# A change to a kernel

A Trainium2 kernel in raw Bass. Each change is traced through the code before it is run; then its result is given, and at the end why.

## The inputs

From the reference program:

~~~python
kernel_name = 'mk_conv_attn_hybrid_d2_conv_nhwc256_r4_432037'
~~~

The reference program's inputs, by name, type and shape:

~~~text
x: float32 [4, 16, 16, 64]
L0_conv_offset_w: float32 [3, 3, 64, 27]
L0_conv_offset_b: float32 [1, 1, 1, 27]
L0_conv_dcn_weight: float32 [64, 64, 3, 3]
L1_attn_w_qkv: float32 [768, 64]
L1_attn_w_out: float32 [64, 256]
L1_attn_b_out: float32 [64]
L1_attn_w1: float32 [256, 64]
L1_attn_wv: float32 [256, 64]
L1_attn_w2: float32 [64, 256]
L1_attn_ln1_g: float32 [64]
L1_attn_ln1_b: float32 [64]
L1_attn_ln2_g: float32 [64]
L1_attn_ln2_b: float32 [64]
L1_ffn_U_i: float32 [64, 64]
L1_ffn_V_i: float32 [64, 64]
L1_ffn_b_i: float32 [64]
L1_ffn_U_f: float32 [64, 64]
L1_ffn_V_f: float32 [64, 64]
L1_ffn_b_f: float32 [64]
L1_ffn_U_c: float32 [64, 64]
L1_ffn_V_c: float32 [64, 64]
L1_ffn_b_c: float32 [64]
L1_ffn_U_o: float32 [64, 64]
L1_ffn_V_o: float32 [64, 64]
L1_ffn_b_o: float32 [64]
~~~

## The kernel

This version passes the check below. Parts that the changes do not touch are left out, as marked.

~~~python
from contextlib import ExitStack
import numpy as np
import concourse.bass as bass
from concourse import mybir
F32 = mybir.dt.float32
BF16 = mybir.dt.bfloat16
ALU = mybir.AluOpType
ACT = mybir.ActivationFunctionType
AX = mybir.AxisListType
P = 128
B, SIDE, C = 4, 16, 64
N = SIDE * SIDE
TAPS = 9
OFFS = 3 * TAPS
OFFS2 = 2 * OFFS
ZC = TAPS * C // 2
HALVES = N // P
NHEADS, HD = 8, 32
HG = NHEADS * HD // P
HPG = NHEADS // HG
DFF = 256
FT = DFF // P
TT = 32
NT = N // TT
STEPS = TT
HC = C // 2
RING = 2 * STEPS
HATS_AT = 3
BATCH = 3
TOKENS_AT = (4, 7, 10)
CHANNELS_AT = (5, 8, 11)
KEYS_AT = (4, 7, 10)
VALUES_AT = (6, 9)
SLOTS = 2 * BATCH
TURNS = 3
UNIT_RING = 4
FIRST = -9
EXP_SHIFT = 20.0
HEADS = (11, 19)
FIRST_TILE_FROM = 18
PROJECT = 18
SUMMED = 21
WIDEN = 20
GELU = 20
PROJECTED = 19
GATED = 22
PRODUCT = 23
NARROW = 24
NARROWED = 26
STATS = (21, 26, 28)
AGGR = (22, 26, 29)
CENTRED = (24, 27)
SCALED = (25, 28, 30)
CELL_INPUT = 30
CELL_READY = 31
LEAD = 32
OUT_LAG = 2
GN_EPS = LN_EPS = 1e-5
COLS_LOAD = 4608
COLS_GROUPS = 4096
NS_STEP = 780
NS_FILL = 54
MOST = 3 * 512
COLS_EARLY = 512
NS_SCORES, NS_TURN, NS_WEIGH, NS_QUERIES = 570, 300, 320, 580
NS_PROJECT, NS_WIDEN, NS_NARROW, NS_INPUT, NS_PRELOAD, NS_STATES = 430, 545, 420, 140, 600, 210
K_ID, K_PAIR = 0, P
K_BASE = K_PAIR + P
K_GRID = K_BASE + HALVES * TAPS * 2
K_MASK = K_GRID + SIDE
K_END = K_MASK
CW_OW, CW_OB = 0, TAPS * OFFS2
CW_END = CW_OB + 1
AW_QKV, AW_OUT, AW_W1, AW_WV = 0, 768, 768 + HG * C, 768 + HG * C + DFF
AW_W2 = AW_WV + DFF
AW_BO = AW_W2 + FT * C
AW_END = AW_BO + 1
LW_V, LW_U, LW_END = 0, 3 * C, 6 * C
VEC_BO, VEC_G1, VEC_B1, VEC_G2, VEC_B2 = range(5)
def hybrid_kernel(nc, x_fm2, x_fm, conv_w, dcn_w, attn_w, lstm_w, vecs, consts, out):
    ctx = ExitStack()
    with ctx:
        def sb(name, shape, dt=F32):
            return ctx.enter_context(nc.sbuf_tensor(name, shape, dt))
        def bank(name):
            return ctx.enter_context(nc.psum_tensor(name, [P, 512], F32))
        def sem(name):
            return ctx.enter_context(nc.semaphore(name))
        X2 = sb("X2", [P, 2, N])
        X = sb("X", [C, B, N])
        CW = sb("CW", [P, CW_END])
        DW = sb("DW", [P, 2, TAPS * C])
        AW = sb("AW", [P, AW_END])
        LW = sb("LW", [C + 1, LW_END])
        VEC = sb("VEC", [P, 5, C])
        K = sb("K", [P, K_END])
# ... lines 97 to 99 left out
        grid = K[:, K_GRID:K_GRID + SIDE]
        OW = CW[:, CW_OW:CW_OB].rearrange("p (t o) -> p t o", t=TAPS)
        OB = CW[0:OFFS2, CW_OB:CW_OB + 1]
        gstat = sb("gstat", [P, 2, 6])
        gmv = sb("gmv", [P, 2, 2])
        gsq = sb("gsq", [P, 2, 1])
        gme = sb("gme", [P, 2, 2])
        gvar = sb("gvar", [P, 2, 1])
        grs = sb("grs", [P, 2, 1])
        XN = sb("XN", [P, 2, SIDE + 2, SIDE + 2])
        XC = sb("XC", [P, 2, N])
        OM = sb("OM", [OFFS2, 2, N])
        POS = sb("POS", [P, 2, B, TAPS, HALVES])
        MK = sb("MK", [P, B, TAPS, HALVES])
        HAT = sb("HAT", [P, 2, B, TAPS, HALVES, SIDE])
        A = sb("A", [P, SLOTS, HALVES, N])
        AT = sb("AT", [P, SLOTS, 2, HALVES, P])
        Z = sb("Z", [P, 2, B, TAPS, C])
        T0F = sb("T0F", [C, B, N])
        T0 = sb("T0", [P, NT, C])
        st0 = sb("st0", [P, B, HALVES, 6])
        mv0 = sb("mv0", [P, B, HALVES, 2])
        rs0 = sb("rs0", [P, B, HALVES])
        T0T = sb("T0T", [P, B, HALVES, C])
        YT = sb("YT", [P, B, HALVES, 2, C])
        Y = sb("Y", [P, NT, C])
        YB = sb("YB", [P, NT, C])
        TB = sb("TB", [P, NT, C])
        YF = sb("YF", [P, B, N])
        KF = sb("KF", [P, HG, B, N])
        V = sb("V", [P, B, HALVES, NHEADS * HD])
        QS = sb("QS", [P, HG, B, TT])
        nmax = sb("nmax", [P, UNIT_RING])
        rinv = sb("rinv", [P, UNIT_RING])
        E = sb("E", [P, UNIT_RING, N])
        ET = sb("ET", [P, 2, HALVES, P])
        O = sb("O", [P, HG, TT, B])
        AY = sb("AY", [P, P])
        R1 = sb("R1", [P, C])
        R2 = sb("R2", [P, C])
        X1 = sb("X1", [P, C])
        GE = sb("GE", [P, FT, P])
        FF = sb("FF", [P, FT, P])
        st = sb("st", [P, 3, 6])
        mv = sb("mv", [P, 3, 2])
        rs = sb("rs", [P, 3, 1])
        half_neg = sb("half_neg", [P, NT])
        T1 = sb("T1", [P, NT, C])
        LN3 = sb("LN3", [P, C])
        XT = sb("XT", [C + 1, NT, TT, B])
        VW = sb("VW", [P, 3, C])
        UW = sb("UW", [C + 1, 3, C])
        H = sb("H", [P, RING, B])
        SU = sb("SU", [C, B, 3])
        TO = sb("TO", [C, B])
        OUT = sb("OUT", [P, 2, C])
        FB = sb("FB", [P, 512], BF16)
# ... lines 157 to 161 left out
        b_x, b_y, b_k = banks[3], banks[6], banks[7]
        b_c0, b_c1, b_cs, b_s0, b_s1, b_et, b_pv, b_t = banks
        b_cell = [b_c0, b_c1]
        b_s = [b_s0, b_s1]
        b_s_first = [b_s1, b_c1, b_et]
        b_et_first, b_pv_first, b_pv_last = b_cs, b_c0, b_et
        CS = b_cs[C:P, 0:3 * B].rearrange("p (b q) -> p b q", q=3)
        TC = b_cs[C:P, 3 * B:4 * B]
        GT = b_cs[0:C, 0:3 * B].rearrange("p (b q) -> p b q", q=3)
        ld_x, ld_x1, ld_cw, ld_dw, ld_aw, ld_lw, ld_k, ld_v, zeroed, fb_zero, cs_zero = (sem(n) for n in (
            "ld_x", "ld_x1", "ld_cw", "ld_dw", "ld_aw", "ld_lw", "ld_k", "ld_v", "zeroed", "fb_zero", "cs_zero"))
        v_link = sem("v_link")
        p_link = sem("p_link")
        gn_sent, gn_avg, gn_var, gn_rs, xn_done, xc_done = (sem(n) for n in (
            "gn_sent", "gn_avg", "gn_var", "gn_rs", "xn_done", "xc_done"))
        om_mm, om_low, om_sb, omt_done, mask_act, dist, hat_abs, hat_act = (sem(n) for n in (
# ... lines 178 to 180 left out
        t0_mm, t0_sb, ln0_st, ln0_mv, ln0_rs, y_done, yt_mm, yf_done = (sem(n) for n in (
            "t0_mm", "t0_sb", "ln0_st", "ln0_mv", "ln0_rs", "y_done", "yt_mm", "yf_done"))
        t0_moved, y_moved, e_first = sem("t0_moved"), sem("y_moved"), sem("e_first")
        k_mm, k_sb, v_mm, v_sb, yb_done = (sem(n) for n in ("k_mm", "k_sb", "v_mm", "v_sb", "yb_done"))
        q_mm, q_done, s_mm, s_max, e_done, e_inv, e_norm, et_mm, et_sb, pv_mm, o_done = (sem(n) for n in (
            "q_mm", "q_done", "s_mm", "s_max", "e_done", "e_inv", "e_norm", "et_mm", "et_sb", "pv_mm", "o_done"))
        yf_mm, o_early = sem("yf_mm"), sem("o_early")
        y_mm, r_done, ay_done, h_mm, ge_done, ff_done, ff_mm, t_mv, t_rs, t1_done, ln3_done, xt_mm, xt_done = (
            sem(n) for n in ("y_mm", "r_done", "ay_done", "h_mm", "ge_done", "ff_done", "ff_mm", "t_mv",
                             "t_rs", "t1_done", "ln3_done", "xt_mm", "xt_done"))
        centred, x1_done = sem("centred"), sem("x1_done")
        s_neg, gated = sem("s_neg"), sem("gated")
        st_done = sem("st_done")
        tp_link = sem("tp_link")
        lw_done, ig_mm, o_mm, gates, o_gate, u_done, cell, tanh_c, h_done = (sem(n) for n in (
            "lw_done", "ig_mm", "o_mm", "gates", "o_gate", "u_done", "cell", "tanh_c", "h_done"))
        out_mm, out_add, stored = (sem(n) for n in ("out_mm", "out_add", "stored"))
        block = ctx.enter_context(nc.Block())
        GROUPS = [(b, k) for b in range(B) for k in range(TAPS)]
        UNITS = [(hg, b) for hg in range(HG) for b in range(B)]
        NU = len(UNITS)
        LAST = NT * STEPS
        def start(m):
            return m * STEPS - LEAD
        def at(g):
            return [(m, g - start(m)) for m in range(NT) if (FIRST if m else FIRST_TILE_FROM) <= g - start(m) < LEAD]
        def leaving(g):
            m, o = divmod(g - OUT_LAG, STEPS)
            return m - 1 if o == 0 and 1 <= m <= NT else None
        SCORES_AT = [-3] + [2 * u - 1 for u in range(1, NU)]
        EXP_AT = [2 * u for u in range(NU)]
        SUM_AT = [2 * u + 1 for u in range(NU)]
        TURN_AT = [2 * u + 2 for u in range(NU)]
        TURNED_AT = [2 * u + 3 for u in range(NU)]
        WEIGH_AT = [2 * u + 4 for u in range(NU)]
        def queries_at(m):
            return -6 if m == 1 else -9
        EVERY = range(start(0) + FIRST_TILE_FROM, LAST + OUT_LAG + 2)
        def unit(m, u):
            return UNITS[u] if m else (u % HG, u // HG)
        def score_bank(m, u):
            return b_s[u % 2] if m else b_s_first[u % 3]
        def sum_of(m, u):
            return score_bank(m, u)[:, N:N + 1]
        def normalised_on_pool(n):
            return n if n <= NU - 2 else max(NU, n) - 2
        def queries_ready(m):
            return B + m
        def gate_out(m, gate, rows, cols):
            half, place = ((0, 0), (0, P), (C, 0))[gate]
            return b_cell[m % 2][half + rows.start:half + rows.stop, place + cols.start:place + cols.stop]
        @block.sync
        def _(sp):
            sp.dma_start(X2[:], x_fm2).then_inc(ld_x, 16)
            sp.dma_start(CW[:], conv_w).then_inc(ld_cw, 16)
            sp.dma_start(DW[:], dcn_w).then_inc(ld_dw, 16)
            sp.dma_start(AW[:], attn_w).then_inc(ld_aw, 16)
            sp.dma_start(VEC[:], vecs.rearrange("(o v) c -> o v c", o=1).to_broadcast([P, 5, C])).then_inc(ld_v, 16)
            for b in range(B):
                sp.wait_ge(t0_sb, b + 1)
                for q in range(P // TT):
                    sp.dma_start(T0[b:P:B, q::P // TT, :], T0T[TT * q:TT * (q + 1), b, :, :]).then_inc(t0_moved, 16)
                sp.wait_ge(y_done, b + 1)
                for q in range(P // TT):
                    sp.dma_start(Y[b:P:B, q::P // TT, :], YT[TT * q:TT * (q + 1), b, :, 0, :]).then_inc(y_moved, 16)
            for m in range(NT):
                sp.wait_ge(out_add, m + 1)
                if m >= 1:
                    sp.wait_ge(stored, 16 * m)
                sp.dma_start(out[m], OUT[:, m % 2, :]).then_inc(stored, 16)
            sp.wait_ge(stored, NT * 16)
        @block.gpsimd
        def _(pool):
            def link(ins, n=[0]):
                n[0] += 1
                ins.then_inc(p_link, 1)
                pool.wait_ge(p_link, n[0])
            nc.gpsimd.memset(XN[:], 0.0).then_inc(zeroed, 1)
            nc.gpsimd.memset(half_neg[:], -0.5).then_inc(zeroed, 1)
            nc.gpsimd.memset(H[:], 0.0).then_inc(zeroed, 1)
            nc.gpsimd.memset(VW[:], 0.0).then_inc(zeroed, 1)
            nc.gpsimd.memset(XT[:], 1.0).then_inc(zeroed, 1)
            nc.gpsimd.memset(SU[:], 1.0).then_inc(zeroed, 1)
            nc.gpsimd.memset(AY[:], 0.0).then_inc(zeroed, 1)
            pool.wait_ge(gn_var, 1)
            link(nc.gpsimd.tensor_scalar(gvar[:], gvar[:], GN_EPS, None, ALU.add))
            nc.gpsimd.tensor_tensor(grs[:, :, 0], gvar[:, :, 0], half_neg[:, 0:2], ALU.pow).then_inc(gn_rs, 1)
            pool.wait_ge(ld_lw, 16)
            for g, s in ((0, 0.5), (1, 1.0), (2, 0.5)):
                nc.gpsimd.tensor_scalar(VW[0:C, g, :], LW[0:C, LW_V + C * g:LW_V + C * (g + 1)], 0.5 * s, None,
                                        ALU.mult).then_inc(lw_done, 1)
                nc.gpsimd.tensor_scalar(UW[:, g, :], LW[:, LW_U + C * g:LW_U + C * (g + 1)], s, None,
                                        ALU.mult).then_inc(lw_done, 1)
            def first_root(b):
                pool.wait_ge(ln0_mv, b + 1)
                link(nc.gpsimd.tensor_scalar(rs0[:, b, :], mv0[:, b, :, 1], LN_EPS, None, ALU.add))
                nc.gpsimd.tensor_tensor(rs0[:, b, :], rs0[:, b, :], half_neg[:, 0:HALVES], ALU.pow).then_inc(ln0_rs, 1)
            def residuals():
                pool.wait_ge(ld_v, 16)
                pool.wait_ge(y_moved, 16 * B * P // TT)
                nc.gpsimd.tensor_tensor(YB[:], Y[:], VEC[:, VEC_BO:VEC_BO + 1, :].to_broadcast([P, NT, C]),
                                        ALU.add).then_inc(yb_done, 1)
                pool.wait_ge(t0_moved, 16 * B * P // TT)
                nc.gpsimd.tensor_tensor(TB[:], T0[:], VEC[:, VEC_B2:VEC_B2 + 1, :].to_broadcast([P, NT, C]),
                                        ALU.add).then_inc(yb_done, 1)
            def inverse_root(m, j):
                i = 3 * m + j + 1
                pool.wait_ge(t_mv, i)
                nc.gpsimd.tensor_scalar(rs[:, j, :], mv[:, j, 1:2], LN_EPS, None, ALU.add).then_inc(tp_link, 1)
                pool.wait_ge(tp_link, i)
                nc.gpsimd.tensor_tensor(rs[:, j, :], rs[:, j, :], half_neg[:, 0:1], ALU.pow).then_inc(t_rs, 1)
            def normalised(m, u):
                i = NU * m + u
                pool.wait_ge(e_inv, i + 1)
                r = i % UNIT_RING
                nc.gpsimd.tensor_scalar(E[:, r, :], E[:, r, :], rinv[:, r:r + 1], 1.0, ALU.mult, ALU.mult
                                        ).then_inc(e_norm, 1)
            for b in range(B):
                first_root(b)
            for u in range(NU - 2):
                normalised(0, u)
            residuals()
            for g in EVERY:
                for m, o in at(g):
                    if m > 0 and o in SUM_AT:
                        normalised(m, SUM_AT.index(o))
                    if o in AGGR:
                        inverse_root(m, AGGR.index(o))
        @block.tensor
        def _(pe):
            def fill(cols, idle):
                while cols >= 128:
                    n = min(cols, 512)
                    nc.tensor.matmul(idle[:, 0:n], FB[:, 0:P], FB[:, 0:n], start=True, stop=True)
                    cols -= n
# ... lines 316 to 382 left out
            def channels(b):
                pe.wait_ge(y_done, b + 1)
                for h in range(HALVES):
                    mm = nc.tensor.transpose(b_x[:, P * h:P * (h + 1)], YT[:, b, h, :, :].rearrange("p d c -> p (d c)"),
                                             ident)
                mm.then_inc(yt_mm, 1)
            def keys_queries(b):
                pe.wait_ge(ld_aw, 16)
                pe.wait_ge(yf_done, b + 1)
                if b == 0:
                    pe.wait_ge(z_sb, 4 * B)
                else:
                    pe.wait_ge(v_sb, 2 * b)
                for hg in range(HG):
                    r = slice(C * hg, C * (hg + 1))
                    nc.tensor.matmul((b_y, b_k)[hg][:, 0:N], AW[r, AW_QKV + 256 + P * hg:AW_QKV + 256 + P * (hg + 1)],
                                     YF[r, b, :], start=True, stop=True).then_inc(k_mm, 1)
                for hg in range(HG):
                    if b == B - 1:
                        mm = nc.tensor.matmul(b_x[:, TT * hg:TT * (hg + 1)], AW[0:C, AW_QKV + P * hg:AW_QKV + P * (hg + 1)],
                                              YF[0:C, b, 0:TT], start=True, stop=True)
                    else:
                        r = slice(C * hg, C * (hg + 1))
                        mm = nc.tensor.matmul((b_y, b_k)[hg][:, N:N + TT], AW[r, AW_QKV + P * hg:AW_QKV + P * (hg + 1)],
                                              YF[r, b, 0:TT], start=True, stop=True)
                mm.then_inc(q_mm, 1)
            def values(b):
                pe.wait_ge(k_sb, 2 * (b + 1))
                pe.wait_ge(q_done, b + 1)
                for h in range(HALVES):
                    r = slice(C * h, C * (h + 1))
                    mm = nc.tensor.matmul((b_y, b_k)[h][:, 0:256], YF[r, b, P * h:P * (h + 1)],
                                          AW[r, AW_QKV + 512:AW_QKV + 768], start=True, stop=True)
                mm.then_inc(v_mm, 1)
# ... lines 417 to 423 left out
            def scores(m, u):
                hg, b = unit(m, u)
                i = NU * m + u
                if m == 0:
                    pe.wait_ge(k_sb, 2 * (b + 1))
                    pe.wait_ge(q_done, b + 1)
                elif u == 0:
                    pe.wait_ge(q_done, queries_ready(m))
                if i == 0:
                    pe.wait_ge(t0f_done, 2 * (B - 1))
                elif i == 1:
                    pe.wait_ge(at_sb, len(GROUPS))
                elif i == 2:
                    pe.wait_ge(t0f_done, 2 * B)
                elif m == 0:
                    pe.wait_ge(e_inv, i - 2)
                else:
                    pe.wait_ge(e_inv, i - 1)
                for h in range(HPG):
                    r = slice(HD * h, HD * (h + 1))
                    mm = nc.tensor.matmul(score_bank(m, u)[r, 0:N], QS[r, hg, b, :], KF[r, hg, b, :], start=True, stop=True)
                mm.then_inc(s_mm, 1)
            def turn_probs(m, u):
                i = NU * m + u
                if m >= 1 and u == 0:
                    pe.wait_ge(q_done, queries_ready(m))
                elif i >= 1:
                    pe.wait_ge(et_sb, i)
                if m == 0 and u >= NU - 2:
                    pe.wait_ge(e_first, u - (NU - 2) + 1)
                else:
                    pe.wait_ge(e_norm, normalised_on_pool(i + 1))
                for h in range(HALVES):
                    mm = nc.tensor.transpose((b_et if m else b_et_first)[:, P * h:P * (h + 1)],
                                             E[:, i % UNIT_RING, P * h:P * (h + 1)], ident)
                mm.then_inc(et_mm, 1)
            def weigh(m, u):
                hg, b = unit(m, u)
                i = NU * m + u
                pe.wait_ge(et_sb, i + 1)
                if m == 0:
                    pe.wait_ge(v_sb, 2 * (b + 1))
                if u == 0 and m >= 1:
                    pe.wait_ge(ff_done, m)
                if u == B and m >= 1:
                    pe.wait_ge(o_done, HG * m + 1)
                dst = b_pv if m else b_pv_last if b == B - 1 else b_pv_first
                if m == 0 and u == NU - HG:
                    pe.wait_ge(e_inv, NU - HG)
                for half in range(HALVES):
                    for h in range(HPG):
                        r = slice(HD * h, HD * (h + 1))
                        c = slice(P * hg + HD * h, P * hg + HD * (h + 1))
                        mm = nc.tensor.matmul(dst[r, P * hg + TT * b:P * hg + TT * (b + 1)],
                                              V[:, b, half, c], ET[:, i % 2, half, TT * h:TT * (h + 1)],
                                              start=(half == 0), stop=(half == HALVES - 1), skip_group_check=True)
                mm.then_inc(pv_mm, 1)
# ... lines 481 to 500 left out
            scores(0, 1)
            values(2)
            scores(0, 2)
            channels(3)
            keys_queries(3)
            turn_probs(0, 0)
            scores(0, 3)
            turn_probs(0, 1)
            weigh(0, 0)
            values(3)
            scores(0, 4)
            turn_probs(0, 2)
            weigh(0, 1)
            for u in range(5, NU):
                scores(0, u)
                turn_probs(0, u - 2)
                weigh(0, u - 3)
            for u in (NU - 2, NU - 1):
                turn_probs(0, u)
                weigh(0, u - 1)
            weigh(0, NU - 1)
            def project_turned(m, hg):
                pe.wait_ge(o_done, HG * m + hg + 1)
                if m == 0:
                    pe.wait_ge(o_early, HG)
# ... lines 526 to 548 left out
            def narrow(m):
                pe.wait_ge(ff_done, m + 1)
                for j in range(FT):
                    mm = nc.tensor.matmul(b_t[:, 0:C], FF[:, j, :], AW[:, AW_W2 + C * j:AW_W2 + C * (j + 1)],
                                          start=(j == 0), stop=(j == FT - 1))
                mm.then_inc(ff_mm, 1)
            def turn_input(m):
                pe.wait_ge(ln3_done, m + 1)
                nc.tensor.transpose(b_t[0:C, 0:P], LN3[:], ident).then_inc(xt_mm, 1)
            def turn_states(m):
                pe.wait_ge(h_done, STEPS * (m + 1))
                pe.wait_ge(xt_done, min(m + 2, NT))
                r = slice(STEPS * (m % 2), STEPS * (m % 2) + STEPS)
                nc.tensor.transpose(b_t[:, 0:C], H[0:C, r, :].rearrange("p s b -> p (s b)"), ident[0:C, 0:C]
                                    ).then_inc(out_mm, 1)
            def preload(m):
                pe.wait_ge(xt_done, m + 1)
                if m >= 2:
                    pe.wait_ge(gates, STEPS * (m - 1))
                    pe.wait_ge(o_gate, STEPS * (m - 1))
                else:
                    pe.wait_ge(lw_done, 6)
                    pe.wait_ge(zeroed, 7)
                for gate in range(3):
                    nc.tensor.matmul(gate_out(m, gate, slice(0, C), slice(0, P)), UW[:, gate, :],
                                     XT[:, m, :, :].rearrange("p s b -> p (s b)"), start=(gate != 1), stop=True,
                                     skip_group_check=True)
            def planned(g):
                ns = 0
                for m, o in at(g):
                    ns += NS_QUERIES * (o == queries_at(m)) + NS_SCORES * (o in SCORES_AT) + NS_WEIGH * (o in WEIGH_AT)
                    ns += NS_TURN * (o in TURN_AT) + NS_PROJECT * (o in (PROJECT, PROJECT + 1)) + NS_PROJECT // 2 * (o == PROJECT + 2)
                    ns += NS_WIDEN * (o in (WIDEN, WIDEN + 1)) + NS_NARROW * (o == NARROW)
                    ns += NS_INPUT * (o == CELL_INPUT) + NS_PRELOAD * (o == CELL_READY)
                return ns + NS_STATES * (leaving(g) is not None)
            def beside(g):
                for m, o in at(g):
                    if o == CELL_INPUT:
                        turn_input(m)
                    if o == CELL_READY:
                        preload(m)
                    if o == queries_at(m):
                        queries(m)
                    if m > 0 and o in SCORES_AT:
                        scores(m, SCORES_AT.index(o))
                    if m > 0 and o in WEIGH_AT:
                        weigh(m, WEIGH_AT.index(o))
                    if m > 0 and o in TURN_AT:
                        turn_probs(m, TURN_AT.index(o))
                    if o == PROJECT:
                        project_turned(m, 0)
                        (project_turned if m == 0 else project)(m, 1 if m == 0 else 0)
                    if o == PROJECT + 1:
                        (project if m == 0 else project_turned)(m, 0 if m == 0 else 1)
                    if o == PROJECT + 2:
                        project(m, 1)
                    if o == WIDEN:
                        widen(m, 0)
                    if o == WIDEN + 1:
                        widen(m, 1)
                    if o == NARROW:
                        narrow(m)
                if leaving(g) is not None:
                    turn_states(leaving(g))
            def gate_sums(m, s, gate):
                for r in (slice(0, HC), slice(HC, C)):
                    mm = nc.tensor.matmul(gate_out(m, gate, r, slice(B * s, B * (s + 1))), VW[0:C, gate, r],
                                          H[0:C, (STEPS * m + s - 1) % RING, :], start=False, stop=True,
                                          skip_group_check=True)
                return mm
            for g in EVERY:
                if 0 <= g < LAST:
                    m, s = divmod(g, STEPS)
                    if g >= 1:
                        pe.wait_ge(h_done, g)
                    gate_sums(m, s, 0)
                    gate_sums(m, s, 1).then_inc(ig_mm, 1)
                    idle = b_cell[(m + 1) % 2]
                    cols = min(P * ((NS_STEP - planned(g)) // NS_FILL), MOST)
                    if g == LAST - 1:
                        cols = 0
                    gate_sums(m, s, 2).then_inc(o_mm, 1)
                    fill(cols, idle)
                elif start(0) + PROJECT <= g < start(0) + CELL_READY and not start(0) + PROJECT <= g <= start(0) + PROJECT + 2:
                    fill(COLS_EARLY if g < start(0) + NARROWED else MOST, b_cell[1])
                beside(g)
        @block.scalar
        def _(act):
# ... lines 637 to 645 left out
            def z_out(i):
                b, pt = divmod(i, 2)
                for m in range(2):
                    act.wait_ge(z_mm, 2 * i + m + 1)
                    nc.scalar.copy(Z[:, pt, b, :, :].rearrange("p k f -> p (k f)")[:, ZC * m:ZC * (m + 1)],
                                   b_z[2 * (i % 3) + m][:, 0:ZC]).then_inc(z_sb, 1)
# ... lines 652 to 661 left out
            def hats_abs(b):
                v = HAT[:, :, b, :, :, :].rearrange("p d k h v -> p d (k h v)")
                act.wait_ge(dist, b + 1)
                nc.scalar.activation(v, v, ACT.Abs).then_inc(hat_abs, 1)
            def hats_relu(b):
                v = HAT[:, :, b, :, :, :].rearrange("p d k h v -> p d (k h v)")
                act.wait_ge(hat_abs, b + 1)
                nc.scalar.activation(v, v, ACT.Relu, bias=1.0, scale=-1.0).then_inc(hat_act, 1)
# ... lines 670 to 675 left out
            def tokens_out(b):
                act.wait_ge(t0_mm, b + 1)
                act.wait_ge(ln0_st, b + 1)
                nc.scalar.copy(T0T[:, b, :, :].rearrange("p h c -> p (h c)"), b_x[:, 0:P]).then_inc(t0_sb, 1)
            def channels_out(b):
                act.wait_ge(yt_mm, b + 1)
                nc.scalar.copy(YF[:, b, :], b_x[:, 0:N]).then_inc(yf_done, 1)
            def keys_out(b):
                for hg in range(HG if b < B - 1 else 1):
                    act.wait_ge(k_mm, 2 * b + hg + 1)
                    if hg == 0 and b < B - 1:
                        act.wait_ge(q_done, b + 1)
                    nc.scalar.copy(KF[:, hg, b, :], (b_y, b_k)[hg][:, 0:N]).then_inc(k_sb, 1)
            def values_out(b):
                act.wait_ge(v_mm, b + 1)
                for h in range(HALVES if b < B - 2 else 1):
                    nc.scalar.copy(V[:, b, h, :], (b_y, b_k)[h][:, 0:256]).then_inc(v_sb, 1)
            def exponents(m, u):
                i = NU * m + u
                act.wait_ge(s_max, i + 1)
                if i >= UNIT_RING:
                    act.wait_ge(et_mm, i - UNIT_RING + 1)
                r = i % UNIT_RING
                nc.scalar.activation(E[:, r, :], score_bank(m, u)[:, 0:N], ACT.Sigmoid, bias=nmax[:, r:r + 1],
                                     accum_out=sum_of(m, u)).then_inc(e_done, 1)
            def turned(m, u):
                i = NU * m + u
                act.wait_ge(et_mm, i + 1)
                if i >= 2:
                    act.wait_ge(pv_mm, i - 1)
                nc.scalar.copy(ET[:, i % 2, :, :].rearrange("p h q -> p (h q)"), (b_et if m else b_et_first)[:, 0:N]
                               ).then_inc(et_sb, 1)
            for g, (b, k) in enumerate(GROUPS):
                if k == HATS_AT and b + 1 < B:
# ... lines 710 to 737 left out
            exponents(0, 3)
            values_out(3)
            turned(0, 2)
            for u in range(4, NU):
                exponents(0, u)
                turned(0, u - 1)
            turned(0, NU - 1)
            def queries_out(m):
                act.wait_ge(q_mm, B + m)
                act.wait_ge(s_mm, NU * m)
                nc.scalar.mul(QS[:].rearrange("p g b t -> p (g b t)"), b_et[:, 0:2 * P], HD ** -0.5).then_inc(q_done, 1)
            def gelu(m):
                act.wait_ge(h_mm, 2 * m + 1)
                ge = GE[:].rearrange("p j q -> p (j q)")
                nc.scalar.activation(ge, b_t[:, 0:FT * P], ACT.Erf, scale=2 ** -0.5).then_inc(ge_done, 1)
# ... lines 753 to 779 left out
        def _(dve):
            def link(ins, n=[0]):
                n[0] += 1
                ins.then_inc(v_link, 1)
                dve.wait_ge(v_link, n[0])
            nc.vector.memset(FB[:], 0.0).then_inc(fb_zero, 1)
            dve.wait_ge(ld_x, 16)
            for j in range(2):
                ins = nc.vector.bn_stats(gstat[:, j, :], X2[:, j, :])
            link(ins)
            for j in range(2):
                ins = nc.vector.bn_aggr(gmv[:, j, :], gstat[:, j, :])
# ... lines 792 to 830 left out
            def masked(b):
                dve.wait_ge(hat_act, b + 1)
                v = HAT[:, 0, b, :, :, :].rearrange("p k h v -> p (k h) v")
                m = MK[:, b, :, :].rearrange("p k h -> p (k h)")
                link(nc.vector.tensor_tensor(v, v, m[:, :, None].to_broadcast([P, TAPS * HALVES, SIDE]), ALU.mult))
            def sampled(b):
                dve.wait_ge(cv_mm, TAPS * (b + 1))
                if b == 0:
                    dve.wait_ge(ld_x1, 16)
                low, high = (b_cv[b % 2][C * i:C * (i + 1), 0:N] for i in range(2))
                nc.vector.tensor_tensor(T0F[:, b, :], low, X[:, b, :], ALU.add).then_inc(t0f_done, 1)
                dve.wait_ge(t0f_done, 2 * b + 1)
                nc.vector.tensor_tensor(T0F[:, b, :], high, T0F[:, b, :], ALU.add).then_inc(t0f_done, 1)
            def token_stats(b):
                dve.wait_ge(t0_mm, b + 1)
                for h in range(HALVES):
                    ins = nc.vector.bn_stats(st0[:, b, h, :], b_x[:, C * h:C * (h + 1)])
                ins.then_inc(ln0_st, 1)
                dve.wait_ge(ln0_st, b + 1)
                for h in range(HALVES):
                    ins = nc.vector.bn_aggr(mv0[:, b, h, :], st0[:, b, h, :])
                ins.then_inc(ln0_mv, 1)
            def token_norm(b):
                dve.wait_ge(ln0_rs, b + 1)
                dve.wait_ge(t0_sb, b + 1)
                for h in range(HALVES):
                    ins = nc.vector.tensor_scalar(YT[:, b, h, :, :], T0T[:, b, h, None, :].to_broadcast([P, 2, C]),
                                                  mv0[:, b, h, 0:1], rs0[:, b, h:h + 1], ALU.subtract, ALU.mult)
                ins.then_inc(y_done, 1)
            def first_queries(b):
                dve.wait_ge(q_mm, b + 1)
                if b == B - 1:
                    ins = nc.vector.tensor_scalar(QS[:, :, b, :], b_x[:, 0:HG * TT].rearrange("p (g t) -> p g t", g=HG),
                                                  HD ** -0.5, None, ALU.mult)
                else:
                    for hg in range(HG):
                        ins = nc.vector.tensor_scalar(QS[:, hg, b, :], (b_y, b_k)[hg][:, N:N + TT], HD ** -0.5, None,
                                                      ALU.mult)
                ins.then_inc(q_done, 1)
            def last_keys():
                dve.wait_ge(k_mm, 2 * B)
                nc.vector.tensor_copy(KF[:, 1, B - 1, :], b_k[:, 0:N]).then_inc(k_sb, 1)
            def second_values(b):
                dve.wait_ge(v_mm, b + 1)
                nc.vector.tensor_copy(V[:, b, 1, :], b_k[:, 0:256]).then_inc(v_sb, 1)
# ... lines 876 to 894 left out
            def normalised(u):
                dve.wait_ge(e_inv, u + 1)
                r = u % UNIT_RING
                nc.vector.tensor_scalar(E[:, r, :], E[:, r, :], rinv[:, r:r + 1], None, ALU.mult).then_inc(e_first, 1)
# ... lines 899 to 920 left out
            def heads_early(hg):
                dve.wait_ge(pv_mm, NU - HG)
                nc.vector.tensor_copy(O[:, hg, :, 0:B - 1].rearrange("p t b -> p b t"),
                                      b_pv_first[:, P * hg:P * hg + TT * (B - 1)].rearrange("p (b t) -> p b t", b=B - 1)
                                      ).then_inc(o_early, 1)
            def heads_last(hg):
                dve.wait_ge(pv_mm, NU)
                nc.vector.tensor_copy(O[:, hg, :, B - 1], b_pv_last[:, P * hg + TT * (B - 1):P * (hg + 1)]).then_inc(o_done, 1)
            token_norm(2)
            sampled(3)
            first_queries(2)
# ... lines 932 to 956 left out
            normalised(7)
            for hg in range(HG):
                heads_early(hg)
            for hg in range(HG):
                heads_last(hg)
            def heads_out(m, hg):
                dve.wait_ge(pv_mm, NU * m + B * (hg + 1))
                dve.wait_ge(y_mm, m)
                nc.vector.tensor_copy(O[:, hg, :, :].rearrange("p t b -> p b t"),
                                      b_pv[:, P * hg:P * (hg + 1)].rearrange("p (b t) -> p b t", b=B)).then_inc(o_done, 1)
            def norm_stats(m, j, src):
                nc.vector.bn_stats(st[:, j, :], src).then_inc(st_done, 1)
            def norm_aggr(m, j):
                dve.wait_ge(st_done, 3 * m + j + 1)
                nc.vector.bn_aggr(mv[:, j, :], st[:, j, :]).then_inc(t_mv, 1)
            def norm_apply(m, j, dst, src):
                dve.wait_ge(t_rs, 3 * m + j + 1)
                return nc.vector.tensor_scalar(dst, src, mv[:, j, 0:1], rs[:, j, :], ALU.subtract, ALU.mult)
            def centre(m, j, r, gain):
                dve.wait_ge(t_mv, 3 * m + j + 1)
                nc.vector.scalar_tensor_tensor(out=r, in0=r, scalar=mv[:, j, 0:1], in1=VEC[:, gain, :],
                                               op0=ALU.subtract, op1=ALU.mult).then_inc(centred, 1)
            def scale(m, j, dst, r, bias):
                dve.wait_ge(centred, 2 * m + j + 1)
                dve.wait_ge(t_rs, 3 * m + j + 1)
                return nc.vector.scalar_tensor_tensor(out=dst, in0=r, scalar=rs[:, j, :], in1=bias,
                                                      op0=ALU.mult, op1=ALU.add)
            def beside_gates(g):
                for m, o in at(g):
# ... lines 986 to 992 left out
                        heads_out(m, HEADS.index(o))
                    if o == SUMMED:
                        dve.wait_ge(y_mm, m + 1)
                        if m == 0:
                            dve.wait_ge(yb_done, 1)
                        nc.vector.tensor_tensor(R1[:], b_et[:, 0:C], YB[:, m, :], ALU.add).then_inc(r_done, 1)
                    if m == 0 and o == AGGR[0]:
                        norm_aggr(m, 0)
# ... lines 1001 to 1022 left out
                    if o == CENTRED[1]:
                        centre(m, 1, R2[:], VEC_G2)
                    if o == SCALED[1]:
                        if m == 0:
                            dve.wait_ge(yb_done, 2)
                        scale(m, 1, T1[:, m, :], R2[:], TB[:, m, :]).then_inc(t1_done, 1)
                    if o == AGGR[2]:
                        norm_aggr(m, 2)
# ... lines 1031 to 1132 left out
def kernel(**inputs):
# ... lines 1134 to 1137 left out
    args = [nc.dram_tensor(f"in_{n}", a.shape, F32, kind="ExternalInput").ap() for n, a in arrays.items()]
    out = nc.dram_tensor("out_0_dram", (NT, P, C), F32, kind="ExternalOutput").ap()
# ... lines 1140 to 1144 left out
~~~

## The check

Each version is built for the chip and then run in the instruction-level simulator with its race detector on. The run must end, and the outputs must be finite and agree with the reference within bounds. A version can fail by a data race, a semaphore race, a deadlock, NaN or inf, wrong values, a read of memory that it has not written, or a refusal by the build. The simulator fills memory that was never written with NaN and refuses most reads of bytes that still belong to an earlier tile. The race detector takes semaphore waits and drains, with what follows from them, as order. Queue order serves between TensorE's matmuls and transposes, except in the row-tile case below; on another engine it does not order a compute instruction's write after an earlier compute instruction's read, whatever the distance. It also counts as data races, when nothing orders them, two engines on one PSUM bank and 32-partition quadrant, reads included; two matmuls from different row tiles of one tiling mode into one bank and quadrant; and two Pool instructions in which different Q7 cores both read or both write the same 16 partitions, the cores being counted from each operand's start partition. A wait on an engine's compute instruction covers its earlier compute instructions. Most reads of SBUF or PSUM bytes last written under another tensor's name are refused, padding included.

## Change 1, to the kernel above

~~~diff
--- before.py
+++ after.py
@@ -33,11 +33,13 @@
 VALUES_AT = (6, 9)
 SLOTS = 2 * BATCH
 TURNS = 3
+SOON = 2
 UNIT_RING = 4
 FIRST = -9
 EXP_SHIFT = 20.0
 HEADS = (11, 19)
 FIRST_TILE_FROM = 18
+RESIDUALS = 16
 PROJECT = 18
 SUMMED = 21
 WIDEN = 20
@@ -100,7 +102,7 @@
         grid = K[:, K_GRID:K_GRID + SIDE]
         OW = CW[:, CW_OW:CW_OB].rearrange("p (t o) -> p t o", t=TAPS)
         OB = CW[0:OFFS2, CW_OB:CW_OB + 1]
-        gstat = sb("gstat", [P, 2, 6])
+        gstat = sb("gstat", [P, 2, 9])
         gmv = sb("gmv", [P, 2, 2])
         gsq = sb("gsq", [P, 2, 1])
         gme = sb("gme", [P, 2, 2])
@@ -117,7 +119,7 @@
         Z = sb("Z", [P, 2, B, TAPS, C])
         T0F = sb("T0F", [C, B, N])
         T0 = sb("T0", [P, NT, C])
-        st0 = sb("st0", [P, B, HALVES, 6])
+        st0 = sb("st0", [P, B, HALVES, 9])
         mv0 = sb("mv0", [P, B, HALVES, 2])
         rs0 = sb("rs0", [P, B, HALVES])
         T0T = sb("T0T", [P, B, HALVES, C])
@@ -140,7 +142,7 @@
         X1 = sb("X1", [P, C])
         GE = sb("GE", [P, FT, P])
         FF = sb("FF", [P, FT, P])
-        st = sb("st", [P, 3, 6])
+        st = sb("st", [P, 3, 9])
         mv = sb("mv", [P, 3, 2])
         rs = sb("rs", [P, 3, 1])
         half_neg = sb("half_neg", [P, NT])
@@ -163,15 +165,15 @@
         b_c0, b_c1, b_cs, b_s0, b_s1, b_et, b_pv, b_t = banks
         b_cell = [b_c0, b_c1]
         b_s = [b_s0, b_s1]
-        b_s_first = [b_s1, b_c1, b_et]
+        b_s_first = [b_s1, b_c1, b_et, b_s1, b_c1, b_s0, b_pv, b_t]
         b_et_first, b_pv_first, b_pv_last = b_cs, b_c0, b_et
         CS = b_cs[C:P, 0:3 * B].rearrange("p (b q) -> p b q", q=3)
         TC = b_cs[C:P, 3 * B:4 * B]
         GT = b_cs[0:C, 0:3 * B].rearrange("p (b q) -> p b q", q=3)
         ld_x, ld_x1, ld_cw, ld_dw, ld_aw, ld_lw, ld_k, ld_v, zeroed, fb_zero, cs_zero = (sem(n) for n in (
             "ld_x", "ld_x1", "ld_cw", "ld_dw", "ld_aw", "ld_lw", "ld_k", "ld_v", "zeroed", "fb_zero", "cs_zero"))
+        eps_set = sem("eps_set")
         v_link = sem("v_link")
-        p_link = sem("p_link")
         gn_sent, gn_avg, gn_var, gn_rs, xn_done, xc_done = (sem(n) for n in (
             "gn_sent", "gn_avg", "gn_var", "gn_rs", "xn_done", "xc_done"))
         om_mm, om_low, om_sb, omt_done, mask_act, dist, hat_abs, hat_act = (sem(n) for n in (
@@ -191,7 +193,6 @@
         centred, x1_done = sem("centred"), sem("x1_done")
         s_neg, gated = sem("s_neg"), sem("gated")
         st_done = sem("st_done")
-        tp_link = sem("tp_link")
         lw_done, ig_mm, o_mm, gates, o_gate, u_done, cell, tanh_c, h_done = (sem(n) for n in (
             "lw_done", "ig_mm", "o_mm", "gates", "o_gate", "u_done", "cell", "tanh_c", "h_done"))
         out_mm, out_add, stored = (sem(n) for n in ("out_mm", "out_add", "stored"))
@@ -219,7 +220,9 @@
         def unit(m, u):
             return UNITS[u] if m else (u % HG, u // HG)
         def score_bank(m, u):
-            return b_s[u % 2] if m else b_s_first[u % 3]
+            return b_s[u % 2] if m else b_s_first[u]
+        def turned_bank(m, u):
+            return (b_et if m else b_s1 if u in (5, 7) else b_et_first)[:, 0:N]
         def sum_of(m, u):
             return score_bank(m, u)[:, N:N + 1]
         def normalised_on_pool(n):
@@ -251,10 +254,6 @@
             sp.wait_ge(stored, NT * 16)
         @block.gpsimd
         def _(pool):
-            def link(ins, n=[0]):
-                n[0] += 1
-                ins.then_inc(p_link, 1)
-                pool.wait_ge(p_link, n[0])
             nc.gpsimd.memset(XN[:], 0.0).then_inc(zeroed, 1)
             nc.gpsimd.memset(half_neg[:], -0.5).then_inc(zeroed, 1)
             nc.gpsimd.memset(H[:], 0.0).then_inc(zeroed, 1)
@@ -262,8 +261,8 @@
             nc.gpsimd.memset(XT[:], 1.0).then_inc(zeroed, 1)
             nc.gpsimd.memset(SU[:], 1.0).then_inc(zeroed, 1)
             nc.gpsimd.memset(AY[:], 0.0).then_inc(zeroed, 1)
+            pool.wait_ge(zeroed, 7)
             pool.wait_ge(gn_var, 1)
-            link(nc.gpsimd.tensor_scalar(gvar[:], gvar[:], GN_EPS, None, ALU.add))
             nc.gpsimd.tensor_tensor(grs[:, :, 0], gvar[:, :, 0], half_neg[:, 0:2], ALU.pow).then_inc(gn_rs, 1)
             pool.wait_ge(ld_lw, 16)
             for g, s in ((0, 0.5), (1, 1.0), (2, 0.5)):
@@ -273,22 +272,19 @@
                                         ALU.mult).then_inc(lw_done, 1)
             def first_root(b):
                 pool.wait_ge(ln0_mv, b + 1)
-                link(nc.gpsimd.tensor_scalar(rs0[:, b, :], mv0[:, b, :, 1], LN_EPS, None, ALU.add))
-                nc.gpsimd.tensor_tensor(rs0[:, b, :], rs0[:, b, :], half_neg[:, 0:HALVES], ALU.pow).then_inc(ln0_rs, 1)
-            def residuals():
-                pool.wait_ge(ld_v, 16)
-                pool.wait_ge(y_moved, 16 * B * P // TT)
-                nc.gpsimd.tensor_tensor(YB[:], Y[:], VEC[:, VEC_BO:VEC_BO + 1, :].to_broadcast([P, NT, C]),
-                                        ALU.add).then_inc(yb_done, 1)
-                pool.wait_ge(t0_moved, 16 * B * P // TT)
-                nc.gpsimd.tensor_tensor(TB[:], T0[:], VEC[:, VEC_B2:VEC_B2 + 1, :].to_broadcast([P, NT, C]),
-                                        ALU.add).then_inc(yb_done, 1)
+                nc.gpsimd.tensor_tensor(rs0[:, b, :], mv0[:, b, :, 1], half_neg[:, 0:HALVES], ALU.pow).then_inc(ln0_rs, 1)
+            def residuals(m):
+                if m == 0:
+                    pool.wait_ge(ld_v, 16)
+                    pool.wait_ge(y_moved, 16 * B * P // TT)
+                nc.gpsimd.tensor_tensor(YB[:, m, :], Y[:, m, :], VEC[:, VEC_BO, :], ALU.add).then_inc(yb_done, 1)
+                if m == 0:
+                    pool.wait_ge(t0_moved, 16 * B * P // TT)
+                nc.gpsimd.tensor_tensor(TB[:, m, :], T0[:, m, :], VEC[:, VEC_B2, :], ALU.add).then_inc(yb_done, 1)
             def inverse_root(m, j):
                 i = 3 * m + j + 1
                 pool.wait_ge(t_mv, i)
-                nc.gpsimd.tensor_scalar(rs[:, j, :], mv[:, j, 1:2], LN_EPS, None, ALU.add).then_inc(tp_link, 1)
-                pool.wait_ge(tp_link, i)
-                nc.gpsimd.tensor_tensor(rs[:, j, :], rs[:, j, :], half_neg[:, 0:1], ALU.pow).then_inc(t_rs, 1)
+                nc.gpsimd.tensor_tensor(rs[:, j, :], mv[:, j, 1:2], half_neg[:, 0:1], ALU.pow).then_inc(t_rs, 1)
             def normalised(m, u):
                 i = NU * m + u
                 pool.wait_ge(e_inv, i + 1)
@@ -299,9 +295,11 @@
                 first_root(b)
             for u in range(NU - 2):
                 normalised(0, u)
-            residuals()
+            residuals(0)
             for g in EVERY:
                 for m, o in at(g):
+                    if m > 0 and o == RESIDUALS:
+                        residuals(m)
                     if m > 0 and o in SUM_AT:
                         normalised(m, SUM_AT.index(o))
                     if o in AGGR:
@@ -435,8 +433,10 @@
                     pe.wait_ge(at_sb, len(GROUPS))
                 elif i == 2:
                     pe.wait_ge(t0f_done, 2 * B)
+                elif m == 0 and i <= 4:
+                    pe.wait_ge(e_inv, i - 2)
                 elif m == 0:
-                    pe.wait_ge(e_inv, i - 2)
+                    pe.wait_ge((q_done, v_sb, v_sb)[i - 5], (B, 2 * B, 2 * B)[i - 5])
                 else:
                     pe.wait_ge(e_inv, i - 1)
                 for h in range(HPG):
@@ -447,6 +447,9 @@
                 i = NU * m + u
                 if m >= 1 and u == 0:
                     pe.wait_ge(q_done, queries_ready(m))
+                elif m == 0 and i >= 5:
+                    pe.wait_ge(et_sb, i - 1)
+                    pe.wait_ge(e_inv, 4)
                 elif i >= 1:
                     pe.wait_ge(et_sb, i)
                 if m == 0 and u >= NU - 2:
@@ -454,7 +457,7 @@
                 else:
                     pe.wait_ge(e_norm, normalised_on_pool(i + 1))
                 for h in range(HALVES):
-                    mm = nc.tensor.transpose((b_et if m else b_et_first)[:, P * h:P * (h + 1)],
+                    mm = nc.tensor.transpose(turned_bank(m, u)[:, P * h:P * (h + 1)],
                                              E[:, i % UNIT_RING, P * h:P * (h + 1)], ident)
                 mm.then_inc(et_mm, 1)
             def weigh(m, u):
@@ -501,7 +504,9 @@
             scores(0, 1)
             values(2)
             scores(0, 2)
+            fill(COLS_EARLY, b_pv_first)
             channels(3)
+            fill(COLS_EARLY, b_pv_first)
             keys_queries(3)
             turn_probs(0, 0)
             scores(0, 3)
@@ -511,11 +516,14 @@
             scores(0, 4)
             turn_probs(0, 2)
             weigh(0, 1)
-            for u in range(5, NU):
-                scores(0, u)
-                turn_probs(0, u - 2)
-                weigh(0, u - 3)
-            for u in (NU - 2, NU - 1):
+            scores(0, 5)
+            turn_probs(0, 3)
+            weigh(0, 2)
+            scores(0, 6)
+            scores(0, 7)
+            for u in range(4, NU):
+                if u >= NU - 2:
+                    fill(COLS_EARLY, b_x)
                 turn_probs(0, u)
                 weigh(0, u - 1)
             weigh(0, NU - 1)
@@ -561,6 +569,10 @@
                 r = slice(STEPS * (m % 2), STEPS * (m % 2) + STEPS)
                 nc.tensor.transpose(b_t[:, 0:C], H[0:C, r, :].rearrange("p s b -> p (s b)"), ident[0:C, 0:C]
                                     ).then_inc(out_mm, 1)
+            def preloaded(m, gate, steps, start):
+                return nc.tensor.matmul(gate_out(m, gate, slice(0, C), slice(B * steps.start, B * steps.stop)),
+                                        UW[:, gate, :], XT[:, m, steps, :].rearrange("p s b -> p (s b)"), start=start,
+                                        stop=True, skip_group_check=True)
             def preload(m):
                 pe.wait_ge(xt_done, m + 1)
                 if m >= 2:
@@ -570,9 +582,15 @@
                     pe.wait_ge(lw_done, 6)
                     pe.wait_ge(zeroed, 7)
                 for gate in range(3):
-                    nc.tensor.matmul(gate_out(m, gate, slice(0, C), slice(0, P)), UW[:, gate, :],
-                                     XT[:, m, :, :].rearrange("p s b -> p (s b)"), start=(gate != 1), stop=True,
-                                     skip_group_check=True)
+                    mm = preloaded(m, gate, slice(0, SOON if m == 0 else STEPS), gate != 1)
+                    if m == 0 and gate:
+                        mm.then_inc((ig_mm, o_mm)[gate - 1], 1)
+            def preload_rest():
+                pe.wait_ge(gates, 1)
+                for gate in range(3):
+                    if gate == 2:
+                        pe.wait_ge(o_gate, 1)
+                    preloaded(0, gate, slice(SOON, STEPS), False)
             def planned(g):
                 ns = 0
                 for m, o in at(g):
@@ -621,16 +639,19 @@
                     m, s = divmod(g, STEPS)
                     if g >= 1:
                         pe.wait_ge(h_done, g)
-                    gate_sums(m, s, 0)
-                    gate_sums(m, s, 1).then_inc(ig_mm, 1)
+                        gate_sums(m, s, 0)
+                        gate_sums(m, s, 1).then_inc(ig_mm, 1)
+                    else:
+                        preload_rest()
                     idle = b_cell[(m + 1) % 2]
                     cols = min(P * ((NS_STEP - planned(g)) // NS_FILL), MOST)
                     if g == LAST - 1:
                         cols = 0
-                    gate_sums(m, s, 2).then_inc(o_mm, 1)
+                    if g >= 1:
+                        gate_sums(m, s, 2).then_inc(o_mm, 1)
                     fill(cols, idle)
-                elif start(0) + PROJECT <= g < start(0) + CELL_READY and not start(0) + PROJECT <= g <= start(0) + PROJECT + 2:
-                    fill(COLS_EARLY if g < start(0) + NARROWED else MOST, b_cell[1])
+                elif start(0) + PROJECT + 2 < g < start(0) + CELL_INPUT:
+                    fill(COLS_EARLY if g < start(0) + NARROWED or g == start(0) + CELL_INPUT - 1 else MOST, b_cell[1])
                 beside(g)
         @block.scalar
         def _(act):
@@ -703,7 +724,7 @@
                 act.wait_ge(et_mm, i + 1)
                 if i >= 2:
                     act.wait_ge(pv_mm, i - 1)
-                nc.scalar.copy(ET[:, i % 2, :, :].rearrange("p h q -> p (h q)"), (b_et if m else b_et_first)[:, 0:N]
+                nc.scalar.copy(ET[:, i % 2, :, :].rearrange("p h q -> p (h q)"), turned_bank(m, u)
                                ).then_inc(et_sb, 1)
             for g, (b, k) in enumerate(GROUPS):
                 if k == HATS_AT and b + 1 < B:
@@ -738,10 +759,12 @@
             exponents(0, 3)
             values_out(3)
             turned(0, 2)
+            exponents(0, 4)
+            turned(0, 3)
+            for u in range(5, NU):
+                exponents(0, u)
             for u in range(4, NU):
-                exponents(0, u)
-                turned(0, u - 1)
-            turned(0, NU - 1)
+                turned(0, u)
             def queries_out(m):
                 act.wait_ge(q_mm, B + m)
                 act.wait_ge(s_mm, NU * m)
@@ -783,9 +806,14 @@
                 ins.then_inc(v_link, 1)
                 dve.wait_ge(v_link, n[0])
             nc.vector.memset(FB[:], 0.0).then_inc(fb_zero, 1)
+            for tile, added in ((gstat[:], N * GN_EPS), (st0[:].rearrange("p b h s -> p (b h) s"), C * LN_EPS),
+                                (st[:], C * LN_EPS)):
+                nc.vector.memset(tile[:, :, 6:8], 0.0).then_inc(eps_set, 1)
+                nc.vector.memset(tile[:, :, 8:9], added).then_inc(eps_set, 1)
             dve.wait_ge(ld_x, 16)
             for j in range(2):
-                ins = nc.vector.bn_stats(gstat[:, j, :], X2[:, j, :])
+                ins = nc.vector.bn_stats(gstat[:, j, 0:6], X2[:, j, :])
+            dve.wait_ge(eps_set, 6)
             link(ins)
             for j in range(2):
                 ins = nc.vector.bn_aggr(gmv[:, j, :], gstat[:, j, :])
@@ -844,7 +872,7 @@
             def token_stats(b):
                 dve.wait_ge(t0_mm, b + 1)
                 for h in range(HALVES):
-                    ins = nc.vector.bn_stats(st0[:, b, h, :], b_x[:, C * h:C * (h + 1)])
+                    ins = nc.vector.bn_stats(st0[:, b, h, 0:6], b_x[:, C * h:C * (h + 1)])
                 ins.then_inc(ln0_st, 1)
                 dve.wait_ge(ln0_st, b + 1)
                 for h in range(HALVES):
@@ -923,9 +951,10 @@
                 nc.vector.tensor_copy(O[:, hg, :, 0:B - 1].rearrange("p t b -> p b t"),
                                       b_pv_first[:, P * hg:P * hg + TT * (B - 1)].rearrange("p (b t) -> p b t", b=B - 1)
                                       ).then_inc(o_early, 1)
-            def heads_last(hg):
+            def heads_last():
                 dve.wait_ge(pv_mm, NU)
-                nc.vector.tensor_copy(O[:, hg, :, B - 1], b_pv_last[:, P * hg + TT * (B - 1):P * (hg + 1)]).then_inc(o_done, 1)
+                nc.vector.tensor_copy(O[:, :, :, B - 1], b_pv_last[:, 0:HG * P].rearrange("p (g b t) -> p g b t", g=HG, b=B)
+                                      [:, :, B - 1, :]).then_inc(o_done, HG)
             token_norm(2)
             sampled(3)
             first_queries(2)
@@ -957,15 +986,14 @@
             normalised(7)
             for hg in range(HG):
                 heads_early(hg)
-            for hg in range(HG):
-                heads_last(hg)
+            heads_last()
             def heads_out(m, hg):
                 dve.wait_ge(pv_mm, NU * m + B * (hg + 1))
                 dve.wait_ge(y_mm, m)
                 nc.vector.tensor_copy(O[:, hg, :, :].rearrange("p t b -> p b t"),
                                       b_pv[:, P * hg:P * (hg + 1)].rearrange("p (b t) -> p b t", b=B)).then_inc(o_done, 1)
             def norm_stats(m, j, src):
-                nc.vector.bn_stats(st[:, j, :], src).then_inc(st_done, 1)
+                nc.vector.bn_stats(st[:, j, 0:6], src).then_inc(st_done, 1)
             def norm_aggr(m, j):
                 dve.wait_ge(st_done, 3 * m + j + 1)
                 nc.vector.bn_aggr(mv[:, j, :], st[:, j, :]).then_inc(t_mv, 1)
@@ -993,8 +1021,7 @@
                         heads_out(m, HEADS.index(o))
                     if o == SUMMED:
                         dve.wait_ge(y_mm, m + 1)
-                        if m == 0:
-                            dve.wait_ge(yb_done, 1)
+                        dve.wait_ge(yb_done, 2 * m + 1)
                         nc.vector.tensor_tensor(R1[:], b_et[:, 0:C], YB[:, m, :], ALU.add).then_inc(r_done, 1)
                     if m == 0 and o == AGGR[0]:
                         norm_aggr(m, 0)
@@ -1023,8 +1050,7 @@
                     if o == CENTRED[1]:
                         centre(m, 1, R2[:], VEC_G2)
                     if o == SCALED[1]:
-                        if m == 0:
-                            dve.wait_ge(yb_done, 2)
+                        dve.wait_ge(yb_done, 2 * m + 2)
                         scale(m, 1, T1[:, m, :], R2[:], TB[:, m, :]).then_inc(t1_done, 1)
                     if o == AGGR[2]:
                         norm_aggr(m, 2)
~~~

### Trace

1. Hunks in order.
- Constants `SOON = 2`, `RESIDUALS = 16`.
- `gstat`, `st0`, `st` widen from 6 to 9 columns.
- `b_s_first` becomes eight banks; new `turned_bank` puts tile-0 units 5 and 7 in `b_s1`.
- `eps_set` added; `p_link`, `tp_link` removed.
- Pool: epsilon adds dropped, `wait_ge(zeroed, 7)` added, `residuals` runs per tile.
- PE `scores`, `turn_probs`: new tile-0 waits.
- PE order: fills into `b_pv_first` and `b_x`; scores 5 to 7 move earlier.
- `preload` split, `preload_rest` added, step 0 loses `gate_sums`; fill window changed.
- ACT: `exponents` 5 to 7 now precede `turned` 4 to 7.
- DVE: epsilon memsets, `bn_stats` into `0:6`, merged `heads_last`, per-tile `yb_done` waits.

2. Bank map. `b_c0`=0, `b_c1`=1, `b_cs`=2, `b_s0`=3=`b_x`, `b_s1`=4, `b_et`=5, `b_pv`=6=`b_y`, `b_t`=7=`b_k`. Tile-0 scores use banks 4, 1, 5, 4, 1, 3, 6, 7. Transposes use bank 2, or 4 for u=5, 7. `weigh` writes bank 0 for b<3 and bank 5 for b=3. NU=8.

3. Epsilon triple. Columns 6 to 8 hold (0, 0, n·eps), written by six memsets with six increments. `dve.wait_ge(eps_set, 6)` precedes the first `bn_aggr`, so every byte is written before it is read. If `bn_aggr` sums the third entries and divides by the total count, the variance gains eps. The Trainium skill does not say how it treats a zero-count triple. The lines forming `gvar` (792 to 830) are left out. Numerics stay open.

4. Pool without links. Does `half_neg` still precede its first read? `pool.wait_ge(zeroed, 7)` orders it. `first_root` writes `rs0[:, b]` once, after `ln0_mv`. `inverse_root` overwrites `rs[:, j]` after `t_mv >= 3m+j+1`, an increment from a DVE `bn_aggr` later than tile m-1's read of `rs[:, j]`, and a wait covers earlier instructions of that engine. Consecutive Pool instructions all start at partition 0, so each core keeps its own partitions.

5. `yb_done`. `residuals(m)` gives 2m+1, then 2m+2, from one engine in tile order. It is issued before the loop for m=0 and at o=16 for m > 0, before SUMMED=21 and `SCALED[1]`=28. The `y_moved` and `t0_moved` waits at m=0 cover all tiles. The slices `YB[:, m]` are disjoint, so the counts match their readers.

6. Scores 5 to 7. Unit 5 is (hg 1, b 2), bank 3. `q_done >= 4` covers `first_queries(3)` reading `b_x`; `keys_queries(3)` earlier waited `yf_done >= 4` for the ACT read. Units 6 and 7 use banks 6 and 7 after `v_sb >= 8`, the total of all value copies (2+2+1+1 on ACT, 2 on DVE). Key copies are covered by `k_sb >= 8`. Each score matmul uses row tile 32h and quadrant h, while `values(3)` wrote those banks from row tiles 0 and 64; the `v_sb` wait lies between them.

7. Deadlock in the new order? `exponents(0, i)` waits `et_mm >= i-3`. For i=7 that is `turn_probs(0,3)`, issued before `scores(0,6)`. `turn_probs(0,4)` waits `et_sb >= 4`, and `turned(0,3)` precedes `exponents(0,5)`. `turn_probs(0,5)` waits `et_sb >= 4` as well. `weigh(0,4)` waits `et_sb >= 5`: `turned(0,4)` follows `exponents(0,7)`, needing `s_max >= 8`, `et_mm >= 5` and `pv_mm >= 3`. PE supplies `et_mm >= 5` and `pv_mm >= 3` earlier. `s_max >= 8` depends on the DVE order in lines 932 to 956, left out. A cycle would need `largest(7)` behind a wait on `turn_probs(0,6)` or later; `normalised` waits only on `e_inv`. No cycle shows in the printed lines.

8. `nmax` ring. Slot u%4: unit 7 reuses the slot of unit 3. Previously `scores(0,7)` waited `e_inv >= 5`, which placed the DVE write after exponent 3's read. Now `scores(0,7)` follows `turn_probs(0,3)`, which waited `e_norm >= 4`, hence `e_inv >= 4`, hence exponent 3 done. That chain also covers units 5 and 6. For `rinv[3]`, exponent 7 waits `et_mm >= 4`, after Pool's `normalised(0,3)`. Ordered.

9. Alternating transpose banks. u=5 writes bank 4, last read for unit 3's scores and sum; `e_inv >= 4` covers that. u=6 writes bank 2 after `et_sb >= 5`, i.e. `turned(0,4)` finished. u=7 writes bank 4 after `et_sb >= 6`, i.e. `turned(0,5)`. `ET` slots keep their `pv_mm >= i-1` wait. Bank 5 for `weigh(0,6)` was last used by unit 2, covered by `e_inv >= 6`.

10. Fills into bank 0. They sit around `channels(3)`, before `weigh(0,0)` first writes there. Who else holds bank 0 then? `b_z` and `b_cv` banks are defined in omitted lines. `scores(0,1)` waited `at_sb >= 36` and `scores(0,2)` waited `t0f_done >= 8`, and `z_sb >= 16` came earlier, so the visible early readers are finished.

11. Fills into `b_x`, bank 3, which holds unit 5's scores. The fill at u=6 follows `turn_probs(0,5)`, whose wait is `e_norm >= normalised_on_pool(6)`; 6 <= 6 gives 6. Pool's `normalised(0,5)` waited `e_inv >= 6`, so exponent 5 and its sum read are done. The fill's row tile is the full array, a different tiling mode. This closes through `e_norm`.

12. Later users of banks 6, 7, 4, 3. Unit 7's scores in `b_t` are released by `e_first >= 2` at `turn_probs(0,7)`. Bank 4's last read, `turned(0,7)`, is covered by `weigh(0,7)` waiting `et_sb >= 8`. The bank 1 fills and tile 1's scores come after these on PE.

13. Split preload. Gate 0 writes bank 0, partitions 0:64, columns 0:8, `start=True`, clearing the bits of quadrants 0 and 1. Gate 1 writes columns 128:136 onto clear bits. Gate 2 clears quadrants 2 and 3. `preload_rest` writes columns 8:128 and 136:256 with `start=False` onto clear bits, so it overwrites; step 1 accumulates on columns 4:8, whose bits are set. Skipping step 0's sums is exact, since `H` is zero. `ig_mm` and `o_mm` still reach 1 for step 0. `gates >= 1` and `o_gate >= 1` keep PE out of each half until the step-0 reads finish. A read of gates 0 and 1 after `ig_mm >= 1` overlaps only gate 2's write to other quadrants. The readers are left out; `preload` already uses these two semaphores to release this bank.

14. Fill window. At g=0 the fill into bank 1 precedes `preload(1)` at o=31. The early window shrinks to o=21..29, removing fills only.

15. `heads_last`. The source is [P, 2, 32] at columns 96:128 and 224:256 of bank 5, written by units 6 and 7; `pv_mm >= 8` covers both. `o_done` jumps from 0 to 2: waits for 1 and 2 are both met by this single increment, and later values are unchanged. The Trainium skill's first page, Trainium Kernel Development and Optimization, states that compute semaphores increment by 1, so an increment of 2 is a residual build risk that the printed lines cannot settle.

16. Weighing. No certain fault was found. The riskiest new access is the fill into `b_x` over unit 5's scores, closed by `pe.wait_ge(e_norm, normalised_on_pool(i + 1))` at i=5. Open risks rank as follows: `bn_aggr` over nine columns with a zero count (refusal or NaN), the increment by 2, then the unseen DVE order. The forecast is a pass, with moderate confidence.

Verdict before the run: it passes the check (chance of passing: 62 in 100).

### Result

The version passed the check. It also gave the right result on a Trainium2 chip.

## Why change 1 passed

A near version failed with a data race:

~~~text
PsumBankConflict: PSUM bank conflict (core 0): Activation READ(bank2) and the earlier PE WRITE(bank2) both use PSUM bank 2, partitions 0-31, and nothing orders them: the earlier instruction is PE instruction #323 and engine Activation is only synchronized with PE instructions through #317.
Prior Instruction I-830 :  PE Matmult out=[dt.float32@bank2_set+384:[[512, 128], [1, 128]]] in=[dt.float32@K_set:[[308, 128], [1, 128]], dt.float32@E_set+384:[[1024, 128], [1, 128]]] start_tensor_calc=True stop_tensor_calc=True is_transpose=True tile_size=(128, 128) tile_position=(0, 0)  update:S[et_mm]++1
[cut]
~~~

From that version to this one:

~~~diff
--- before.py
+++ after.py
@@ -223,5 +223,5 @@
             return b_s[u % 2] if m else b_s_first[u]
         def turned_bank(m, u):
-            return b_et[:, 0:N] if m else b_et_first[:, N * (u % 2):N * (u % 2 + 1)]
+            return (b_et if m else b_s1 if u in (5, 7) else b_et_first)[:, 0:N]
         def sum_of(m, u):
             return score_bank(m, u)[:, N:N + 1]
@@ -448,7 +448,8 @@
                 if m >= 1 and u == 0:
                     pe.wait_ge(q_done, queries_ready(m))
-                elif m == 0 and i >= 2:
+                elif m == 0 and i >= 5:
                     pe.wait_ge(et_sb, i - 1)
-                elif m >= 1:
+                    pe.wait_ge(e_inv, 4)
+                elif i >= 1:
                     pe.wait_ge(et_sb, i)
                 if m == 0 and u >= NU - 2:
@@ -586,5 +587,8 @@
                         mm.then_inc((ig_mm, o_mm)[gate - 1], 1)
             def preload_rest():
+                pe.wait_ge(gates, 1)
                 for gate in range(3):
+                    if gate == 2:
+                        pe.wait_ge(o_gate, 1)
                     preloaded(0, gate, slice(SOON, STEPS), False)
             def planned(g):
~~~

The tightest place is tile 0's probability transposes, whose wait on ScalarE's copies is now only `pe.wait_ge(et_sb, i - 1)` for i >= 5, so one transpose may run while ScalarE still copies the one before it. `turned_bank` makes that safe: units 5 and 7 go to `b_s1` (bank 4), unit 6 to `b_cs` (bank 2). Each bank's last copy is covered: `et_sb >= 5` for unit 6, `et_sb >= 6` for unit 7. `pe.wait_ge(e_inv, 4)` releases unit 3's scores from bank 4 before unit 5.

The near version alternated between column halves of bank 2, with the relaxed wait from i >= 2. The message shows a PE transpose at `bank2_set+384` from `E_set+384`: the second half of an odd unit in ring slot 1. Unit 1 had no `et_sb` wait there, and the six PE instructions after #317 up to #323 match the four matmuls of `scores(0, 3)` and the two transposes of unit 1, so the pair is `turn_probs(0, 1)` against `turned(0, 0)` reading columns 0:256.

The deciding rule is in the message and in the Trainium skill's page PSUM — Partial Sum Buffer: two engines on one bank and quadrant collide even at disjoint columns. In the passing version `elif i >= 1: pe.wait_ge(et_sb, i)` separates that pair. The near version on a chip: not run.

The trace in hindsight. Step 9 decided it. Step 7 is right that `turn_probs(0,5)` waits `et_sb >= 4`, but leaves out its waits `e_inv >= 4` and `e_norm >= 6`, and its bound "`turn_probs(0,6)` or later" is too late: `weigh(0,4)` already depends on `s_max >= 8`. Step 1 is false at "scores 5 to 7 move earlier": only `scores(0, 7)` moves in the PE order, while units 5 and 6 only change bank and wait. Step 8 is false at "That chain also covers units 5 and 6" for unit 5: `scores(0, 5)` is issued before `turn_probs(0, 3)` and is covered by `e_norm >= 3` in `turn_probs(0, 2)`. Step 8's "exponent 7 waits `et_mm >= 4`" is right; no other number fails a recount. The runs, simulator and chip, settle the nine-column `bn_aggr` input (step 3), the increment by 2 (step 15) and the absence of a cycle (step 7). Steps 3, 7, 10 and 13 rested on left-out lines. Step 2 assumed that `banks[i]` is physical bank i; the message agrees for bank 2.

To carry over. When a wait is relaxed so that a PE write overlaps another engine's PSUM read, check that the two buffers lie in different banks or quadrants; two column halves of one bank do not count. Then find the wait that releases the borrowed bank from its last reader.
